# A change to a kernel

A Trainium2 kernel in Tile. Each change is traced through the code before it is run; then its result is given, and at the end why.

## The inputs

From the reference program:

~~~python
kernel_name = 'mk_seq_preln_d1_jaxref_r4_48d2ce'
~~~

The reference program's inputs, by name, type and shape:

~~~text
L0_attn_x: float32 [4, 2048, 256]
L0_attn_ln_w: float32 [256]
L0_attn_ln_b: float32 [256]
L0_attn_W_in: float32 [256, 1024]
L0_attn_conv_w: float32 [512, 1, 4]
L0_attn_conv_b: float32 [512]
L0_attn_W_xproj: float32 [512, 144]
L0_attn_W_dt: float32 [16, 512]
L0_attn_b_dt: float32 [512]
L0_attn_A_log: float32 [512, 64]
L0_attn_D: float32 [512]
L0_attn_W_out: float32 [512, 256]
L0_ffn_w_gate: int32 [768, 256]
L0_ffn_w_up: int32 [768, 256]
L0_ffn_w_down: int32 [256, 768]
~~~

## The kernel

This version passes the check below.

~~~python
import numpy as np
from contextlib import ExitStack
import concourse.bass as bass
import concourse.tile as tile
import concourse.bacc as _bacc
from concourse import mybir
from concourse.bass_utils import run_bass_kernel_spmd
from concourse.masks import make_identity
from concourse._compat import with_exitstack
F32 = mybir.dt.float32
BF16 = mybir.dt.bfloat16
I32 = mybir.dt.int32
AF = mybir.ActivationFunctionType
ALU = mybir.AluOpType
PSUM = bass.MemoryType.PSUM
DRAM = bass.MemoryType.DRAM
P = 128
T = 512
DM = 256
DI = 512
NS = 64
HID = 768
EPS = 1e-5
NSLOT = 6
EXP_LN = "natural_log_exp_and_others"
DVE_PAIRS = 3
LA = 3
C_AT = [0, 0] + [round(64 * k / 15) for k in range(1, 16)] + [64] * 16
EVAC_AT = [10, 18]
EXT_AT = 20
LOAD_AT = [15, 2, 5, 8]
RATE = 450
CLUSTER_AT = (9, 10, 11)
def layout_constants():
    sel = np.zeros((96, 16, 128), np.float32)
    for s in range(3):
        for d in range(2):
            for p in range(16):
                sel[s * 32 + d * 16 + p, p, d * 64 : (d + 1) * 64] = 1.0
    ext = np.zeros((128, 8, 32), np.float32)
    perm = np.zeros((128, 128), np.float32)
    for cg in range(4):
        for i in range(2):
            for t in range(8):
                for d in range(2):
                    c = (t % 2) * 16 + d * 8 + cg * 2 + i
                    ext[cg * 32 + i * 16 + 2 * t + d, t, c] = 1.0
                    perm[(t // 2) * 32 + c, d * 64 + (cg * 2 + i) * 8 + t] = 1.0
    return sel, ext, perm
@with_exitstack
def mamba_ffn_kernel(
    ctx: ExitStack,
    tc: tile.TileContext,
    x, ln_w, ln_b, W_in, conv_w, conv_b, W_xproj, W_dt, b_dt, A_log, Dp, W_out,
    w_gate, w_up, w_down, sel, ext, perm, out,
):
    nc = tc.nc
    B, L, _ = x.shape
    NQ = L // T
    ctx.enter_context(tc.manual_schedule())
    cp = ctx.enter_context(tc.tile_pool(name="cp", bufs=1))
    wk = ctx.enter_context(tc.tile_pool(name="wk", bufs=1))
    pd = ctx.enter_context(tc.tile_pool(name="pd", bufs=2, space=PSUM))
    pe = ctx.enter_context(tc.tile_pool(name="pe", bufs=4, space=PSUM))
    pc = ctx.enter_context(tc.tile_pool(name="pc", bufs=2, space=PSUM))
    dr = ctx.enter_context(tc.tile_pool(name="dr", bufs=2, space=DRAM))
    held = [0]
    def done():
        held[0] -= 1
    def dense_ps(name):
        held[0] += 1
        return pd.tile([P, T], F32, tag="dense", name=name)
    def w8(name):
        return wk.tile([P, 4, T], F32, tag="w8", name=name, bufs=2)
    def w4(name):
        return wk.tile([P, 2, T], F32, tag="w4", name=name, bufs=3)
    def w2(name):
        return wk.tile([P, T], F32, tag="w2", name=name, bufs=4)
    def w1(name):
        return wk.tile([P, T], BF16, tag="w1", name=name, bufs=3)
    def small(name, n):
        return wk.tile([P, n], F32, tag="sm%d" % n, name=name, bufs=4)
    nc.scalar.preload_act_table_set(EXP_LN)
    ident = cp.tile([P, P], F32, tag="ident", name="ident")
    make_identity(nc, ident)
    eps = cp.tile([P, 1], F32, tag="eps", name="eps")
    nc.vector.memset(eps, EPS)
    ring = cp.tile([P, NSLOT, 8, T], F32, tag="ring", name="ring")
    win = cp.tile([P, 2, 2 * DI], F32, tag="win", name="win")
    nc.sync.dma_start(win, W_in.rearrange("(k p) n -> p k n", p=P))
    wx = cp.tile([P, 4, 16], F32, tag="wx", name="wx")
    wxp = cp.tile([P, 4, 32], F32, tag="wxp", name="wxp")
    wbc = cp.tile([P, 4, 128], F32, tag="wbc", name="wbc")
    wxv = W_xproj.rearrange("(k p) n -> p k n", p=P)
    nc.sync.dma_start(wx, wxv[:, :, 0:16])
    nc.sync.dma_start(wbc, wxv[:, :, 16:144])
    nc.vector.memset(wxp, 0.0)
    nc.vector.tensor_copy(wxp[:, :, 0:16], wx)
    wdt = cp.tile([P, DI], F32, tag="wdt", name="wdt")
    nc.vector.memset(wdt, 0.0)
    for k in range(4):
        nc.sync.dma_start(wdt[32 * k : 32 * k + 16, :], W_dt)
    wout = cp.tile([P, 4, DM], F32, tag="wout", name="wout")
    nc.sync.dma_start(wout, W_out.rearrange("(k p) n -> p k n", p=P))
    cw = cp.tile([P, 4, 4], F32, tag="cw", name="cw")
    nc.sync.dma_start(cw, conv_w.rearrange("(k p) o t -> p k (o t)", p=P))
    cb = cp.tile([P, 4], F32, tag="cb", name="cb")
    nc.sync.dma_start(cb, conv_b.rearrange("(k p) -> p k", p=P))
    bdt = cp.tile([P, 4], F32, tag="bdt", name="bdt")
    nc.sync.dma_start(bdt, b_dt.rearrange("(k p) -> p k", p=P))
    dd = cp.tile([P, 4], F32, tag="dd", name="dd")
    nc.sync.dma_start(dd, Dp.rearrange("(k p) -> p k", p=P))
    lnw = cp.tile([P, 2], F32, tag="lnw", name="lnw")
    nc.sync.dma_start(lnw, ln_w.rearrange("(k p) -> p k", p=P))
    lnb = cp.tile([P, 2], F32, tag="lnb", name="lnb")
    nc.sync.dma_start(lnb, ln_b.rearrange("(k p) -> p k", p=P))
    selb = cp.tile([96, 16, P], BF16, tag="selb", name="selb")
    sv = sel.rearrange("k p m -> k (p m)")
    for h in range(4):
        st = w2("selst%d" % h)
        nc.sync.dma_start(st[0:96, :], sv[:, h * T : (h + 1) * T])
        nc.vector.tensor_copy(
            selb.rearrange("k p m -> k (p m)")[:, h * T : (h + 1) * T], st[0:96, :]
        )
    exs = cp.tile([P, 8, 32], F32, tag="exs", name="exs")
    nc.sync.dma_start(exs, ext)
    prm = cp.tile([P, P], F32, tag="prm", name="prm")
    nc.sync.dma_start(prm, perm)
    a2 = cp.tile([P, 2, P], F32, tag="a2", name="a2")
    al = w2("al")[:, 0:256]
    alv = al.rearrange("p (d j n) -> p j d n", d=2, j=2)
    nc.sync.dma_start(
        al.rearrange("p (k n) -> p k n", k=4), A_log.rearrange("(k p) n -> p k n", p=P)
    )
    al2 = w2("al2")[:, 0:256]
    al2v = al2.rearrange("p (j d n) -> p j d n", d=2, j=2)
    nc.vector.tensor_copy(al2v, alv)
    pa = dense_ps("pa")
    for j in range(2):
        nc.tensor.transpose(pa[:, j * P : (j + 1) * P], al2[:, j * P : (j + 1) * P], ident)
    a2f = a2.rearrange("p j n -> p (j n)")
    nc.scalar.activation(a2f, pa[:, 0:256], AF.Exp)
    nc.vector.tensor_scalar(a2f, a2f, -1.0, None, ALU.mult)
    wgu = cp.tile([P, 2, 2 * HID], F32, tag="wgu", name="wgu")
    wd = cp.tile([P, 6, DM], F32, tag="wd", name="wd")
    for m, src in enumerate((w_gate, w_up)):
        for k in range(6):
            ti = wk.tile([P, DM], I32, tag="w2", name="wi%d_%d" % (m, k), bufs=4)
            nc.sync.dma_start(ti, src[k * P : (k + 1) * P, :])
            tf = w2("wf%d_%d" % (m, k))[:, 0:DM]
            nc.vector.tensor_scalar(tf, ti, 1.0 / 127.0, None, ALU.mult)
            pw = dense_ps("pw%d_%d" % (m, k))
            for c in range(2):
                nc.tensor.transpose(
                    pw[:, c * P : (c + 1) * P], tf[:, c * P : (c + 1) * P], ident
                )
            nc.scalar.copy(
                wgu[:, :, m * HID + k * P : m * HID + (k + 1) * P],
                pw[:, 0:256].rearrange("p (c m) -> p c m", c=2),
            )
    for c in range(2):
        for k3 in range(3):
            ti = wk.tile([P, DM], I32, tag="w2", name="wdi%d_%d" % (c, k3), bufs=4)
            nc.sync.dma_start(
                ti, w_down[c * P : (c + 1) * P, k3 * DM : (k3 + 1) * DM]
            )
            tf = w2("wdf%d_%d" % (c, k3))[:, 0:DM]
            nc.vector.tensor_scalar(tf, ti, 1.0 / 127.0, None, ALU.mult)
            pw = dense_ps("pwd%d_%d" % (c, k3))
            for j in range(2):
                nc.tensor.transpose(
                    pw[:, j * P : (j + 1) * P], tf[:, j * P : (j + 1) * P], ident
                )
            nc.scalar.copy(
                wd[:, k3 * 2 : k3 * 2 + 2, c * P : (c + 1) * P],
                pw[:, 0:256].rearrange("p (j m) -> p j m", j=2),
            )
    cz = cp.tile([P, 64, 32], F32, tag="cz", name="cz")
    nc.vector.memset(cz.rearrange("p a b -> p (a b)"), 0.0)
    carry = cp.tile([P, 256], F32, tag="carry", name="carry")
    ctail = cp.tile([P, 4, 3], F32, tag="ctail", name="ctail")
    def layer_stats(src, name):
        mv = wk.tile([P, 4, 2], F32, tag="mv", name="mv" + name, bufs=2)
        for s in range(4):
            st = wk.tile([P, 6], F32, tag="bst", name="st%s%d" % (name, s), bufs=4)
            nc.vector.bn_stats(st, src[:, s, :])
            nc.vector.bn_aggr(mv[:, s, :], st)
            if s == 1:
                yield
        return mv
    def layer_scale(mv, name):
        ve = small("ve" + name, 4)
        nc.vector.tensor_scalar(ve, mv[:, :, 1], EPS, None, ALU.add)
        rs = small("rs" + name, 4)
        nc.scalar.activation(rs, ve, AF.Ln)
        nc.scalar.activation(rs, rs, AF.Exp, scale=-0.5)
        yield
        t = small("nt" + name, 4)
        nc.vector.tensor_tensor(t, rs, rs, ALU.mult)
        nc.vector.scalar_tensor_tensor(t, t, -0.5, ve, ALU.mult, ALU.mult)
        nc.vector.scalar_tensor_tensor(rs, t, 1.5, rs, ALU.add, ALU.mult)
        nm = small("nm" + name, 4)
        nc.vector.scalar_tensor_tensor(nm, mv[:, :, 0], -1.0, rs, ALU.mult, ALU.mult)
        return rs, nm
    def as_tok(t):
        return t.rearrange("p a t -> p (a t)").rearrange("p (s c) -> p s c", s=4)
    def normalise(dst, src, sc):
        rs, nm = sc
        for s in range(4):
            nc.scalar.activation(
                dst[:, s, :], src[:, s, :], AF.Identity, bias=nm[:, s : s + 1], scale=rs[:, s : s + 1]
            )
            if s == 1:
                yield
        yield
    def stream(jobs):
        pend = None
        for mms, ev in jobs:
            ps = None
            for f, cost in mms:
                if pend:
                    pend[0](pend[1])
                    done()
                    pend = None
                ps = f(ps)
                yield cost
            pend = (ev, ps)
        pend[0](pend[1])
        done()
        yield
    def transposes(src, c, name):
        def f(ps):
            ps = dense_ps("pt%s_%d" % (name, c))
            for s in range(4):
                nc.tensor.transpose(ps[:, s * P : (s + 1) * P], src[:, s, c * P : (c + 1) * P], ident)
            return ps
        return [(f, 440)]
    def project(w, o, xT, name):
        def piece(c):
            def f(ps):
                if c == 0:
                    ps = dense_ps(name)
                nc.tensor.matmul(ps, w[:, c, o : o + P], xT[:, c, :], start=(c == 0), stop=(c == 1))
                return ps
            return f
        return [(piece(0), 860), (piece(1), 860)]
    def front(F):
        nm_, b, q = F["nm"], F["b"], F["q"]
        xt = as_tok(w4("x" + nm_))
        tok = x[b, q * T : (q + 1) * T, :].rearrange("(s p) c -> p s c", p=P)
        nc.sync.dma_start(xt, tok)
        for _ in range(3):
            yield
        mv = yield from layer_stats(xt, "a" + nm_)
        sc = yield from layer_scale(mv, "a" + nm_)
        xn = as_tok(w4("xn" + nm_))
        yield from normalise(xn, xt, sc)
        mv = yield from layer_stats(xn, "b" + nm_)
        sc = yield from layer_scale(mv, "b" + nm_)
        nc.vector.tensor_tensor(xt, xt, xn, ALU.add)
        rsum = dr.tile([P, 4, DM], F32, tag="rsum", name="rsum" + nm_)
        nc.sync.dma_start(rsum, xt)
        yield
        yield from normalise(xn, xn, sc)
        xnT = w4("xnT" + nm_)
        def ev_t(c):
            def ev(ps):
                nc.scalar.activation(
                    xnT[:, c, :], ps, AF.Identity, bias=lnb[:, c : c + 1], scale=lnw[:, c : c + 1]
                )
            return ev
        yield from stream([(transposes(xn, c, "f" + nm_), ev_t(c)) for c in range(2)])
        u = w8("u" + nm_)
        xis = {}
        def conv(k):
            xi = xis.pop(k)
            for j in range(3):
                nc.vector.scalar_tensor_tensor(
                    u[:, k, :], xi[:, j : j + T], cw[:, k, j : j + 1], u[:, k, :], ALU.mult, ALU.add
                )
            nc.vector.tensor_copy(ctail[:, k, :], xi[:, T : T + 3])
        def ev_x(k):
            def ev(ps):
                if k:
                    conv(k - 1)
                xi = wk.tile([P, T + 3], F32, tag="xi", name="xi%s_%d" % (nm_, k), bufs=1)
                xis[k] = xi
                if q == 0:
                    nc.vector.memset(xi[:, 0:3], 0.0)
                else:
                    nc.vector.tensor_copy(xi[:, 0:3], ctail[:, k, :])
                nc.scalar.copy(xi[:, 3 : T + 3], ps)
                nc.scalar.activation(
                    u[:, k, :], ps, AF.Identity, bias=cb[:, k : k + 1], scale=cw[:, k, 3:4]
                )
            return ev
        szs = []
        def ev_z(k):
            def ev(ps):
                if k == 0:
                    conv(3)
                if k % 2 == 0:
                    szs.append(w4("sz%s_%d" % (nm_, k)))
                nc.scalar.copy(szs[k // 2][:, k % 2, :], ps)
            return ev
        jobs = [(project(win, k * P, xnT, "pi%s_%d" % (nm_, k)), ev_x(k)) for k in range(4)]
        jobs += [(project(win, DI + k * P, xnT, "pz%s_%d" % (nm_, k)), ev_z(k)) for k in range(4)]
        yield from stream(jobs)
        yield -1
        nc.scalar.activation(u, u, AF.Silu)
        for h in range(2):
            nc.scalar.activation(szs[h], szs[h], AF.Silu)
        nc.scalar.preload_act_table_set(EXP_LN)
        yield
        szd = dr.tile([P, 4, T], F32, tag="szd", name="szd" + nm_)
        qd = dr.tile([P, 4, T], F32, tag="qd", name="qd" + nm_)
        b2 = wk.tile([P, T], F32, tag="b2", name="b2" + nm_, bufs=2)
        c2 = wk.tile([P, T], F32, tag="c2", name="c2" + nm_, bufs=1)
        dtr = w2("dtr" + nm_)
        def mm_bc(k):
            def f(ps):
                if k == 0:
                    ps = dense_ps("pb" + nm_)
                nc.tensor.matmul(ps, wbc[:, k, :], u[:, k, :], start=(k == 0), stop=(k == 3))
                return ps
            return f
        def ev_bc(ps):
            nc.scalar.copy(b2[0:64, :], ps[0:64, :])
            nc.scalar.copy(c2[64:128, :], ps[64:128, :])
            nc.sync.dma_start(b2[64:128, :], b2[0:64, :])
            nc.sync.dma_start(c2[0:64, :], c2[64:128, :])
        def mm_dt(ps):
            ps = dense_ps("pdt" + nm_)
            for k in range(4):
                nc.tensor.matmul(
                    ps[32 * k : 32 * k + 32, :], wxp[:, k, :], u[:, k, :], start=True, stop=True
                )
            return ps
        def ev_dt(ps):
            nc.scalar.copy(dtr, ps)
        yield from stream(
            [([(mm_dt, 940)], ev_dt), ([(mm_bc(k), 860) for k in range(4)], ev_bc)]
        )
        dusc = dr.tile([DI, T], F32, tag="dusc", name="dusc" + nm_)
        dsc = dr.tile([3, DI, T], BF16, tag="dsc", name="dsc" + nm_)
        for k in range(4):
            pv = dense_ps("pv%s_%d" % (nm_, k))
            nc.tensor.matmul(pv, wdt[:, k * P : (k + 1) * P], dtr, start=True, stop=True)
            yield 860
            e = w2("e%s_%d" % (nm_, k))
            nc.scalar.activation(e, pv, AF.Abs, bias=bdt[:, k : k + 1])
            r = w2("r%s_%d" % (nm_, k))
            nc.scalar.activation(r, pv, AF.Relu, bias=bdt[:, k : k + 1])
            done()
            nc.scalar.activation(e, e, AF.Exp, scale=-1.0)
            yield
            yield
            w = w2("w%s_%d" % (nm_, k))
            nc.vector.tensor_scalar(w, e, 1.0, None, ALU.add)
            nc.vector.scalar_tensor_tensor(e, w, -1.0, e, ALU.add, ALU.subtract)
            yield
            yield
            nc.scalar.activation(w, w, AF.Ln)
            yield
            nc.vector.tensor_tensor(w, w, e, ALU.subtract)
            nc.vector.tensor_tensor(r, r, w, ALU.add)
            nc.vector.tensor_tensor(w, r, u[:, k, :], ALU.mult)
            nc.sync.dma_start(dusc[k * P : (k + 1) * P, :], w)
            yield
            yield
            hi = w1("hi%s_%d" % (nm_, k))
            nc.scalar.copy(hi, r)
            nc.vector.tensor_tensor(e, r, hi, ALU.subtract)
            yield
            yield
            mid = w1("mid%s_%d" % (nm_, k))
            nc.scalar.copy(mid, e)
            lo = w1("lo%s_%d" % (nm_, k))
            nc.vector.tensor_tensor(lo, e, mid, ALU.subtract)
            for i, part in enumerate((hi, mid, lo)):
                nc.sync.dma_start(dsc[i, k * P : (k + 1) * P, :], part)
        F.update(b2=b2, c2=c2, dusc=dusc, dsc=dsc)
        for k in range(4):
            qq = w2("qq%s_%d" % (nm_, k))
            nc.vector.scalar_tensor_tensor(
                qq, u[:, k, :], dd[:, k : k + 1], szs[k // 2][:, k % 2, :], ALU.mult, ALU.mult
            )
            nc.sync.dma_start(qd[:, k, :], qq)
            if k % 2 == 1:
                nc.sync.dma_start(szd[:, k - 1 : k + 1, :], szs[k // 2])
            yield
        F.update(rsum=rsum, szd=szd, qd=qd)
    def y_half(F, hf):
        nm_ = F["nm"]
        if hf == 0:
            F["y2"] = w8("y2" + nm_)
        y2 = F["y2"]
        for rh in range(2):
            py = dense_ps("py%s_%d_%d" % (nm_, hf, rh))
            for r in range(4):
                nc.tensor.matmul(
                    py[:, r * P : (r + 1) * P], F["yt"][:, rh * 4 + r, :], prm, start=True, stop=True
                )
            yv = y2.rearrange("p (d h) t -> p d h t", d=2)[:, :, hf, rh * 256 : (rh + 1) * 256]
            yv4 = yv.rearrange("p d (r t) -> p d r t", r=4)
            for w, d_ in enumerate((F["szd"], F["qd"])):
                t_ = wk.tile([P, T], F32, tag="yl", name="yl%s_%d_%d_%d" % (nm_, hf, rh, w), bufs=1)
                nc.sync.dma_start(
                    t_.rearrange("p (d t) -> p d t", d=2),
                    d_.rearrange("p (d h) t -> p d h t", d=2)[:, :, hf, rh * 256 : (rh + 1) * 256],
                )
                for n in range(4):
                    yield 220 if w == 0 else 0
                if w == 0:
                    nc.vector.tensor_tensor(
                        yv4,
                        py.rearrange("p (r d t) -> p d r t", r=4, d=2),
                        t_.rearrange("p (d r t) -> p d r t", d=2, r=4),
                        ALU.mult,
                    )
                    done()
                else:
                    nc.vector.tensor_tensor(yv, yv, t_.rearrange("p (d t) -> p d t", d=2), ALU.add)
    def back(F):
        nm_ = F["nm"]
        y2 = F["y2"]
        x1 = as_tok(w4("x1" + nm_))
        nc.sync.dma_start(x1, F["rsum"])
        def mm_tok(w, src, h, s2, k0, k1, kn, name):
            def f(ps):
                if s2 == 0 and k0 == 0:
                    ps = dense_ps(name)
                s = h * 2 + s2
                for k in range(k0, k1):
                    nc.tensor.matmul(
                        ps[:, s2 * DM : (s2 + 1) * DM],
                        src(k)[:, s * P : (s + 1) * P],
                        w[:, k, :],
                        start=(k == 0),
                        stop=(k == kn - 1),
                    )
                return ps
            return (f, 430 * (k1 - k0))
        def ev_add(h):
            def ev(ps):
                xv = x1[:, h * 2 : h * 2 + 2, :]
                nc.vector.tensor_tensor(xv, xv, ps.rearrange("p (s c) -> p s c", s=2), ALU.add)
            return ev
        yield from stream(
            [
                (
                    [
                        mm_tok(wout, lambda k: y2[:, k, :], h, s2, k0, k0 + 2, 4, "po%s_%d" % (nm_, h))
                        for s2 in range(2)
                        for k0 in (0, 2)
                    ],
                    ev_add(h),
                )
                for h in range(2)
            ]
        )
        mv = yield from layer_stats(x1, "c" + nm_)
        sc = yield from layer_scale(mv, "c" + nm_)
        xn = as_tok(w4("x1n" + nm_))
        yield from normalise(xn, x1, sc)
        xT = w4("x1T" + nm_)
        def ev_t(c):
            def ev(ps):
                nc.scalar.copy(xT[:, c, :], ps)
            return ev
        yield from stream([(transposes(xn, c, "b" + nm_), ev_t(c)) for c in range(2)])
        hma = w8("hma" + nm_)
        hmb = w4("hmb" + nm_)
        hms = [hma[:, k, :] for k in range(4)] + [hmb[:, k, :] for k in range(2)]
        def ev_g(k):
            def ev(ps):
                nc.scalar.copy(hms[k], ps)
            return ev
        def ev_u(k):
            def ev(ps):
                nc.vector.tensor_tensor(hms[k], hms[k], ps, ALU.mult)
            return ev
        yield from stream(
            [(project(wgu, k * P, xT, "pg%s_%d" % (nm_, k)), ev_g(k)) for k in range(6)]
        )
        yield -1
        nc.scalar.activation(hma, hma, AF.Silu)
        nc.scalar.activation(hmb, hmb, AF.Silu)
        nc.scalar.preload_act_table_set(EXP_LN)
        yield from stream(
            [(project(wgu, HID + k * P, xT, "pu%s_%d" % (nm_, k)), ev_u(k)) for k in range(6)]
        )
        yield from stream(
            [
                (
                    [
                        mm_tok(wd, lambda k: hms[k], h, s2, k0, k0 + 2, 6, "pf%s_%d" % (nm_, h))
                        for s2 in range(2)
                        for k0 in (0, 2, 4)
                    ],
                    ev_add(h),
                )
                for h in range(2)
            ]
        )
        tok = out[F["b"], F["q"] * T : (F["q"] + 1) * T, :].rearrange("(s p) c -> p s c", p=P)
        nc.sync.dma_start(tok, x1)
        yield
    def fill_cz(F):
        c2v = F["c2"].rearrange("p (k i t) -> p k i t", i=2, t=8)
        czv = cz.rearrange("p (k i) (j t d) -> p k i j t d", i=2, j=2, d=2)
        for d in range(2):
            for i in range(2):
                nc.vector.tensor_copy(
                    czv[d * 64 : (d + 1) * 64, :, i, i, :, d],
                    c2v[d * 64 : (d + 1) * 64, :, i, :],
                )
    seq = []
    for b in range(B):
        for q in range(NQ):
            seq.append({"nm": "%d_%d" % (b, q), "b": b, "q": q})
    NG = len(seq) * 16
    groups = {}
    mdone = set()
    def place(G):
        F, g = seq[G // 16], G % 16
        s0 = (2 * G) % NSLOT
        return F, g, s0
    def load_delta(G):
        F, g, s0 = place(G)
        stk = wk.tile([96, T], BF16, tag="stk", name="stk%d" % G, bufs=3)
        dv = F["dsc"].rearrange("s (d p) t -> s d p t", d=2)
        nc.sync.dma_start(stk, dv[:, :, g * 16 : (g + 1) * 16, :])
        groups[G] = stk
    def load_du(G, a):
        F, g, s0 = place(G)
        duv = F["dusc"].rearrange("(d p) t -> d p t", d=2)
        src = duv[:, g * 16 + a : g * 16 + a + 4, :].rearrange("d p t -> d (p t)")
        nc.sync.dma_start(
            ring[:, s0 + a // 8, a % 8 : a % 8 + 4, :].rearrange("p a t -> p (a t)"),
            src[:, None, :].to_broadcast([2, 64, 4 * T]),
        )
    def load_group(G):
        load_delta(G)
        for a in range(0, 16, 4):
            load_du(G, a)
    def mult_once(G, k, eng):
        if G < NG and (G, k) not in mdone:
            mdone.add((G, k))
            a0, a1 = ((0, DVE_PAIRS), (DVE_PAIRS, 4), (4, 8), (8, 12), (12, 16))[k]
            mult(G, eng, a0, a1)
    def mult(G, eng, a0, a1):
        F, g, s0 = place(G)
        a = a0
        while a < a1:
            m = min(4 - a % 4, a1 - a)
            v = ring[:, s0 + a // 8, a % 8 : a % 8 + m, :]
            eng.tensor_tensor(v, v, F["b2"][:, None, :].to_broadcast([P, m, T]), ALU.mult)
            a += m
    aps = {}
    def delta_mm(i):
        G, p = i // 16, i % 16
        if G >= NG:
            return
        pp = pe.tile([P, T], F32, tag="exp", name="pp%d" % i)
        nc.tensor.matmul(pp, selb[:, p, :], groups[G], start=True, stop=True)
        aps[i] = pp
    def exp_step(i):
        G, p = i // 16, i % 16
        if G >= NG:
            return
        idx = (G % 16) * 16 + p
        nc.scalar.activation(aps[i], aps[i], AF.Exp, scale=a2f[:, idx : idx + 1])
    def scan_step(i):
        G, p = i // 16, i % 16
        F, g, s0 = place(G)
        idx = g * 16 + p
        v = ring[:, s0 + p // 8, p % 8, :]
        init = 0.0 if F["q"] == 0 else carry[:, idx : idx + 1]
        nc.vector.tensor_tensor_scan(v, aps.pop(i), v, init, ALU.mult, ALU.add)
    def carry_out(G):
        F, g, s0 = place(G)
        nc.vector.tensor_copy(
            carry[:, g * 16 : (g + 1) * 16].rearrange("p (s a) -> p s a", s=2),
            ring[:, s0 : s0 + 2, :, T - 1],
        )
    con = {}
    def contract(G, step):
        F, g, s0 = place(G)
        hv = ring[:, s0 : s0 + 2].rearrange("p s a t -> p (s a) t")
        if step == 0 and g == 0:
            fill_cz(F)
        for n in range(C_AT[step], C_AT[step + 1]):
            r8, k = n // 8, n % 8
            hb, r = r8 // 4, r8 % 4
            if n % 32 == 0:
                con["pm%d" % hb] = pc.tile([P, 4, P], F32, tag="pm", name="pm%d_%d" % (G, hb))
            cg, i = k % 4, k // 4
            blk = r8 * 8 + cg * 2 + i
            nc.tensor.matmul(
                con["pm%d" % hb][cg * 32 : cg * 32 + 32, r, :],
                cz[:, blk, :],
                hv[:, :, blk * 8 : blk * 8 + 8],
                start=(i == 0),
                stop=(i == 1),
            )
        if step in EVAC_AT:
            hb = EVAC_AT.index(step)
            if hb == 0:
                con["mm"] = wk.tile([P, 8, 16, 8], F32, tag="mm", name="mm%d" % G, bufs=1)
            nc.scalar.copy(
                con["mm"][:, hb * 4 : hb * 4 + 4].rearrange("p r a t -> p (r a t)"),
                con["pm%d" % hb].rearrange("p r m -> p (r m)"),
            )
        if step == EXT_AT:
            con["ext"] = (G, con["mm"])
        if step >= EXT_AT and con.get("ext", (None,))[0] == G and (held[0] <= 1 or step == 31):
            mm = con.pop("ext")[1]
            ex = dense_ps("ex%d" % G)
            con["ex"] = (G, step, ex)
            for jl in range(2):
                for jh in range(4):
                    nc.tensor.matmul(
                        ex[jh * 32 : jh * 32 + 32, 0:P],
                        exs[:, jh * 2 + jl, :],
                        mm[:, :, :, jh * 2 + jl],
                        start=(jl == 0),
                        stop=(jl == 1),
                    )
        if "ex" in con and con["ex"][0] == G and (step >= con["ex"][1] + 2 or step == 31):
            ex = con.pop("ex")[2]
            if g % 8 == 0:
                F["yt"] = wk.tile([P, 8, P], F32, tag="yt", name="yt%d" % G, bufs=1)
            nc.scalar.copy(
                F["yt"][:, :, (g % 8) * 16 : (g % 8) * 16 + 16],
                ex[:, 0:P].rearrange("p (r a) -> p r a", r=8),
            )
            done()
            if g % 8 == 7:
                urgent.append(y_half(F, g // 8))
                if g == 15:
                    work.append(back(F))
                    n = G // 16 + 2
                    if n < len(seq):
                        work.append(front(seq[n]))
    work = []
    held[0] = 0
    late = [0]
    urgent = []
    stat = [[0, 0], [0, 0]]
    on_urgent = [False]
    wait = [False]
    now = [0, 0]
    credit = [0]
    def dense_step(force=False):
        if not force:
            credit[0] = min(credit[0] + RATE, 3 * RATE)
            if credit[0] < 0:
                return
        while urgent or work:
            if not urgent:
                on_urgent[0] = False
            if urgent and (on_urgent[0] or held[0] <= 1):
                on_urgent[0] = True
                src = urgent
            else:
                src = work
            try:
                if src is work and wait[0]:
                    if not force and now[1] not in CLUSTER_AT:
                        return
                    wait[0] = False
                    mult_once(now[0] + 1, 0, nc.vector)
                    mult_once(now[0] + 1, 4, nc.vector)
                cst = next(src[0]) or 0
                if cst < 0:
                    wait[0], cst = True, 0
                credit[0] -= cst
                stat[src is urgent][0] += 1
                stat[src is urgent][1] += cst
                return
            except StopIteration:
                src.pop(0)
                on_urgent[0] = False
    for _ in front(seq[0]):
        pass
    load_group(0)
    load_group(1)
    for k in range(5):
        mult_once(0, k, nc.gpsimd)
    mult_once(1, 1, nc.gpsimd)
    for i in range(LA):
        delta_mm(i)
    exp_step(0)
    exp_step(1)
    if len(seq) > 1:
        work.append(front(seq[1]))
    for G in range(NG + 2):
        for p in range(16):
            i = G * 16 + p
            if G < NG:
                delta_mm(i + LA)
                exp_step(i + 2)
                scan_step(i)
                if p == 15:
                    carry_out(G)
            if 0 < G <= NG:
                contract(G - 1, p)
            if 1 < G:
                contract(G - 2, p + 16)
            if p == LOAD_AT[0] and 1 < G + 2 < NG:
                if (G + 2) % 16 == 0:
                    while "dsc" not in seq[(G + 2) // 16]:
                        late[0] += 1
                        dense_step(True)
                load_delta(G + 2)
                load_du(G + 2, 0)
                mult_once(G + 2, 1, nc.gpsimd)
            if p in LOAD_AT[1:] and G + 1 < NG:
                k = LOAD_AT.index(p)
                if G > 0:
                    load_du(G + 1, 4 * k)
                if k < 3:
                    mult_once(G + 1, 1 + k, nc.gpsimd)
            if p == 12:
                mult_once(G + 1, 4, nc.gpsimd)
                mult_once(G + 1, 0, nc.vector)
            now[0], now[1] = G, p
            dense_step()
    while urgent or work:
        dense_step(True)
    print("late", late, stat)
def kernel(
    L0_attn_x, L0_attn_ln_w, L0_attn_ln_b, L0_attn_W_in, L0_attn_conv_w, L0_attn_conv_b,
    L0_attn_W_xproj, L0_attn_W_dt, L0_attn_b_dt, L0_attn_A_log, L0_attn_D, L0_attn_W_out,
    L0_ffn_w_gate, L0_ffn_w_up, L0_ffn_w_down,
):
    arrays = [
        L0_attn_x, L0_attn_ln_w, L0_attn_ln_b, L0_attn_W_in, L0_attn_conv_w, L0_attn_conv_b,
        L0_attn_W_xproj, L0_attn_W_dt, L0_attn_b_dt, L0_attn_A_log, L0_attn_D, L0_attn_W_out,
        L0_ffn_w_gate, L0_ffn_w_up, L0_ffn_w_down,
    ]
    arrays = [np.ascontiguousarray(a) for a in arrays] + list(layout_constants())
    nc = _bacc.Bacc("TRN2", target_bir_lowering=False, num_devices=1)
    aps = []
    ins = {}
    for i, a in enumerate(arrays):
        name = "in%d" % i
        aps.append(
            nc.dram_tensor(name, a.shape, mybir.dt.from_np(a.dtype), kind="ExternalInput").ap()
        )
        ins[name] = a
    o = nc.dram_tensor("out", L0_attn_x.shape, F32, kind="ExternalOutput").ap()
    with tile.TileContext(nc) as tc:
        mamba_ffn_kernel(tc, *aps, o)
    r = run_bass_kernel_spmd(nc, [ins], core_ids=[0])
    return r.results[0]["out"]
~~~

## The check

Each version is built for the chip and then run in the instruction-level simulator with its race detector on. The run must end, and the outputs must be finite and agree with the reference within bounds. A version can fail by a data race, a semaphore race, a deadlock, NaN or inf, wrong values, a read of memory that it has not written, or a refusal by the build. The simulator fills memory that was never written with NaN and refuses most reads of bytes that still belong to an earlier tile. Tile gives a tile its slot at its first write; tiles of one tag take their slots in the order in which the code first writes them, while other ready work may be reordered; a deadlock over slots is found when the kernel is built.

## Change 1, to the kernel above

~~~diff
--- before.py
+++ after.py
@@ -30,13 +30,14 @@
 EXT_AT = 20
 LOAD_AT = [15, 2, 5, 8]
 RATE = 450
-CLUSTER_AT = (9, 10, 11)
+CLUSTER_AT = (12, 13)
 def layout_constants():
-    sel = np.zeros((96, 16, 128), np.float32)
-    for s in range(3):
-        for d in range(2):
-            for p in range(16):
-                sel[s * 32 + d * 16 + p, p, d * 64 : (d + 1) * 64] = 1.0
+    sel = np.zeros((128, 4, 128), np.float32)
+    for j in range(4):
+        for s in range(3):
+            for d in range(2):
+                for p in range(4):
+                    sel[j * 32 + s * 8 + d * 4 + p, p, d * 64 : (d + 1) * 64] = 1.0
     ext = np.zeros((128, 8, 32), np.float32)
     perm = np.zeros((128, 128), np.float32)
     for cg in range(4):
@@ -114,14 +115,10 @@
     nc.sync.dma_start(lnw, ln_w.rearrange("(k p) -> p k", p=P))
     lnb = cp.tile([P, 2], F32, tag="lnb", name="lnb")
     nc.sync.dma_start(lnb, ln_b.rearrange("(k p) -> p k", p=P))
-    selb = cp.tile([96, 16, P], BF16, tag="selb", name="selb")
-    sv = sel.rearrange("k p m -> k (p m)")
-    for h in range(4):
-        st = w2("selst%d" % h)
-        nc.sync.dma_start(st[0:96, :], sv[:, h * T : (h + 1) * T])
-        nc.vector.tensor_copy(
-            selb.rearrange("k p m -> k (p m)")[:, h * T : (h + 1) * T], st[0:96, :]
-        )
+    selb = cp.tile([P, 4, P], BF16, tag="selb", name="selb")
+    st = w2("selst")
+    nc.sync.dma_start(st, sel.rearrange("k p m -> k (p m)"))
+    nc.vector.tensor_copy(selb.rearrange("k p m -> k (p m)"), st)
     exs = cp.tile([P, 8, 32], F32, tag="exs", name="exs")
     nc.sync.dma_start(exs, ext)
     prm = cp.tile([P, P], F32, tag="prm", name="prm")
@@ -187,13 +184,17 @@
             nc.vector.bn_aggr(mv[:, s, :], st)
             if s == 1:
                 yield
-        return mv
-    def layer_scale(mv, name):
         ve = small("ve" + name, 4)
         nc.vector.tensor_scalar(ve, mv[:, :, 1], EPS, None, ALU.add)
+        yield
+        yield
+        return mv, ve
+    def layer_scale(stats, name):
+        mv, ve = stats
         rs = small("rs" + name, 4)
         nc.scalar.activation(rs, ve, AF.Ln)
         nc.scalar.activation(rs, rs, AF.Exp, scale=-0.5)
+        yield
         yield
         t = small("nt" + name, 4)
         nc.vector.tensor_tensor(t, rs, rs, ALU.mult)
@@ -249,7 +250,7 @@
         xt = as_tok(w4("x" + nm_))
         tok = x[b, q * T : (q + 1) * T, :].rearrange("(s p) c -> p s c", p=P)
         nc.sync.dma_start(xt, tok)
-        for _ in range(3):
+        for _ in range(8):
             yield
         mv = yield from layer_stats(xt, "a" + nm_)
         sc = yield from layer_scale(mv, "a" + nm_)
@@ -279,20 +280,27 @@
                     u[:, k, :], xi[:, j : j + T], cw[:, k, j : j + 1], u[:, k, :], ALU.mult, ALU.add
                 )
             nc.vector.tensor_copy(ctail[:, k, :], xi[:, T : T + 3])
-        def ev_x(k):
-            def ev(ps):
-                if k:
-                    conv(k - 1)
-                xi = wk.tile([P, T + 3], F32, tag="xi", name="xi%s_%d" % (nm_, k), bufs=1)
+        def halo(k):
+            if k not in xis:
+                xi = wk.tile([P, T + 3], F32, tag="xi", name="xi%s_%d" % (nm_, k), bufs=2)
                 xis[k] = xi
                 if q == 0:
                     nc.vector.memset(xi[:, 0:3], 0.0)
                 else:
                     nc.vector.tensor_copy(xi[:, 0:3], ctail[:, k, :])
+            return xis[k]
+        halo(0)
+        def ev_x(k):
+            def ev(ps):
+                xi = halo(k)
                 nc.scalar.copy(xi[:, 3 : T + 3], ps)
                 nc.scalar.activation(
                     u[:, k, :], ps, AF.Identity, bias=cb[:, k : k + 1], scale=cw[:, k, 3:4]
                 )
+                if k:
+                    conv(k - 1)
+                if k < 3:
+                    halo(k + 1)
             return ev
         szs = []
         def ev_z(k):
@@ -341,9 +349,11 @@
         yield from stream(
             [([(mm_dt, 940)], ev_dt), ([(mm_bc(k), 860) for k in range(4)], ev_bc)]
         )
-        dusc = dr.tile([DI, T], F32, tag="dusc", name="dusc" + nm_)
-        dsc = dr.tile([3, DI, T], BF16, tag="dsc", name="dsc" + nm_)
-        for k in range(4):
+        F.update(b2=b2, c2=c2, dusc=[], dsc=[])
+        for n, k in enumerate((0, 2, 1, 3)):
+            if n % 2 == 0:
+                dusc = dr.tile([2, P, T], F32, tag="dusc%d" % (n // 2), name="dusc%s_%d" % (nm_, n))
+                dsc = dr.tile([3, 2, P, T], BF16, tag="dsc%d" % (n // 2), name="dsc%s_%d" % (nm_, n))
             pv = dense_ps("pv%s_%d" % (nm_, k))
             nc.tensor.matmul(pv, wdt[:, k * P : (k + 1) * P], dtr, start=True, stop=True)
             yield 860
@@ -365,21 +375,25 @@
             nc.vector.tensor_tensor(w, w, e, ALU.subtract)
             nc.vector.tensor_tensor(r, r, w, ALU.add)
             nc.vector.tensor_tensor(w, r, u[:, k, :], ALU.mult)
-            nc.sync.dma_start(dusc[k * P : (k + 1) * P, :], w)
+            nc.sync.dma_start(dusc[n % 2], w)
             yield
             yield
             hi = w1("hi%s_%d" % (nm_, k))
             nc.scalar.copy(hi, r)
+            yield
             nc.vector.tensor_tensor(e, r, hi, ALU.subtract)
             yield
             yield
             mid = w1("mid%s_%d" % (nm_, k))
             nc.scalar.copy(mid, e)
+            yield
             lo = w1("lo%s_%d" % (nm_, k))
             nc.vector.tensor_tensor(lo, e, mid, ALU.subtract)
             for i, part in enumerate((hi, mid, lo)):
-                nc.sync.dma_start(dsc[i, k * P : (k + 1) * P, :], part)
-        F.update(b2=b2, c2=c2, dusc=dusc, dsc=dsc)
+                nc.sync.dma_start(dsc[i, n % 2], part)
+            if n % 2 == 1:
+                F["dusc"].append(dusc)
+                F["dsc"].append(dsc)
         for k in range(4):
             qq = w2("qq%s_%d" % (nm_, k))
             nc.vector.scalar_tensor_tensor(
@@ -403,24 +417,24 @@
                 )
             yv = y2.rearrange("p (d h) t -> p d h t", d=2)[:, :, hf, rh * 256 : (rh + 1) * 256]
             yv4 = yv.rearrange("p d (r t) -> p d r t", r=4)
+            ld = []
             for w, d_ in enumerate((F["szd"], F["qd"])):
-                t_ = wk.tile([P, T], F32, tag="yl", name="yl%s_%d_%d_%d" % (nm_, hf, rh, w), bufs=1)
+                t_ = wk.tile([P, T], F32, tag="yl", name="yl%s_%d_%d_%d" % (nm_, hf, rh, w), bufs=2)
                 nc.sync.dma_start(
                     t_.rearrange("p (d t) -> p d t", d=2),
                     d_.rearrange("p (d h) t -> p d h t", d=2)[:, :, hf, rh * 256 : (rh + 1) * 256],
                 )
-                for n in range(4):
-                    yield 220 if w == 0 else 0
-                if w == 0:
-                    nc.vector.tensor_tensor(
-                        yv4,
-                        py.rearrange("p (r d t) -> p d r t", r=4, d=2),
-                        t_.rearrange("p (d r t) -> p d r t", d=2, r=4),
-                        ALU.mult,
-                    )
-                    done()
-                else:
-                    nc.vector.tensor_tensor(yv, yv, t_.rearrange("p (d t) -> p d t", d=2), ALU.add)
+                ld.append(t_)
+            for n in range(6):
+                yield 150
+            nc.vector.tensor_tensor(
+                yv4,
+                py.rearrange("p (r d t) -> p d r t", r=4, d=2),
+                ld[0].rearrange("p (d r t) -> p d r t", d=2, r=4),
+                ALU.mult,
+            )
+            done()
+            nc.vector.tensor_tensor(yv, yv, ld[1].rearrange("p (d t) -> p d t", d=2), ALU.add)
     def back(F):
         nm_ = F["nm"]
         y2 = F["y2"]
@@ -528,14 +542,17 @@
         return F, g, s0
     def load_delta(G):
         F, g, s0 = place(G)
-        stk = wk.tile([96, T], BF16, tag="stk", name="stk%d" % G, bufs=3)
-        dv = F["dsc"].rearrange("s (d p) t -> s d p t", d=2)
-        nc.sync.dma_start(stk, dv[:, :, g * 16 : (g + 1) * 16, :])
+        stk = wk.tile([P, T], BF16, tag="stk", name="stk%d" % G, bufs=2)
+        h, r = g // 8, (g % 8) * 16
+        for j in range(4):
+            nc.sync.dma_start(
+                stk[32 * j : 32 * j + 24, :], F["dsc"][h][:, :, r + 4 * j : r + 4 * j + 4, :]
+            )
         groups[G] = stk
     def load_du(G, a):
         F, g, s0 = place(G)
-        duv = F["dusc"].rearrange("(d p) t -> d p t", d=2)
-        src = duv[:, g * 16 + a : g * 16 + a + 4, :].rearrange("d p t -> d (p t)")
+        h, r = g // 8, (g % 8) * 16 + a
+        src = F["dusc"][h][:, r : r + 4, :].rearrange("d p t -> d (p t)")
         nc.sync.dma_start(
             ring[:, s0 + a // 8, a % 8 : a % 8 + 4, :].rearrange("p a t -> p (a t)"),
             src[:, None, :].to_broadcast([2, 64, 4 * T]),
@@ -563,7 +580,10 @@
         if G >= NG:
             return
         pp = pe.tile([P, T], F32, tag="exp", name="pp%d" % i)
-        nc.tensor.matmul(pp, selb[:, p, :], groups[G], start=True, stop=True)
+        r = 32 * (p // 4)
+        nc.tensor.matmul(
+            pp, selb[r : r + 24, p % 4, :], groups[G][r : r + 24, :], start=True, stop=True
+        )
         aps[i] = pp
     def exp_step(i):
         G, p = i // 16, i % 16
@@ -710,7 +730,7 @@
                 contract(G - 2, p + 16)
             if p == LOAD_AT[0] and 1 < G + 2 < NG:
                 if (G + 2) % 16 == 0:
-                    while "dsc" not in seq[(G + 2) // 16]:
+                    while not seq[(G + 2) // 16].get("dsc"):
                         late[0] += 1
                         dense_step(True)
                 load_delta(G + 2)
@@ -722,7 +742,7 @@
                     load_du(G + 1, 4 * k)
                 if k < 3:
                     mult_once(G + 1, 1 + k, nc.gpsimd)
-            if p == 12:
+            if p == 14:
                 mult_once(G + 1, 4, nc.gpsimd)
                 mult_once(G + 1, 0, nc.vector)
             now[0], now[1] = G, p
~~~

### Trace

1. The hunks in order.
 - `CLUSTER_AT` becomes (12, 13).
 - `sel` and `selb` become [128, 4, 128], with rows j*32 + s*8 + d*4 + p. One staging tile `st` replaces four.
 - `layer_stats` now makes `ve` and returns a pair; `layer_scale` unpacks it; yields are added.
 - `xi` gets bufs=2, and `halo` fills its first three columns ahead of time.
 - `dusc`/`dsc` become two DRAM tiles each (tags `dusc0`, `dusc1`, `dsc0`, `dsc1`), with k order 0, 2, 1, 3.
 - `yl` gets bufs=2 and both loads come before the yields.
 - `stk` becomes [P, T] with bufs=2, filled by four DMAs.
 - `delta_mm` uses 24 rows at 32*(p//4).
 - The late loop tests the list, and the fallback multiplies move to p == 14.

2. Selector against stack. `stk[32 * j : 32 * j + 24, :]` takes `F["dsc"][h][:, :, r + 4 * j : r + 4 * j + 4, :]`, shape [3, 2, 4, 512], so 24 rows in order s*8 + d*4 + p. `sel` has its one at exactly that row for p%4. For p = 0: r = 0, rows 0–23, slot 0. For p = 6: r = 32, slot 2, channel 4*1+2 = 6. For p = 15: r = 96, slot 3, channel 15. The sum hi+mid+lo is the same three terms. Rows 24–31 of each quadrant of `stk` are never written; does anything read them? `groups[G][r : r + 24, :]` stops before them.

3. Legality of the matmul. Both operands start at 0, 32, 64 or 96 with K = 24. The Trainium skill's TensorE page allows row tile positions 0/32/64/96 matching the operand start. Its PSUM page warns that different row tiles must not write one bank at the same time. Each `pp` is [128, 512] fp32, one bank, from a four-slot pool. `pp` i and i+4 share a bank with different row tiles, but the slot passes only after `scan_step(i)` has read it, and that scan depends on matmul i. Ordered.

4. `stk` with two slots. `load_delta(G + 2)` is issued at p = 15 of G. The last read of `stk` G is `delta_mm(i + LA)` with p + 3 = 15, at p = 12. At p = 13, 14, 15 the reads are of G+1. So stk G+2 takes the slot of stk G, whose readers already stand earlier in the code, and G+1 keeps the other slot. For G = 0: groups 0 and 1 preloaded, group 2 loaded at p = 15. No cycle.

5. DRAM split. The old index was channel d*256 + g*16 + p. With h = g//8 that is d*256 + h*128 + (g%8)*16 + p, so block k = 2d + h. Tile 0 receives n=0 → k=0 and n=1 → k=2, which is d=0,1 for h=0. Tile 1 receives k=1 and k=3. `r = (g % 8) * 16 + a` matches. For g = 15, a = 12: r = 124, rows 124–127, in bounds.

6. List entry present at use? The late loop stops once `dsc[0]` exists. Group g = 8 needs `F["dsc"][1]`. From g = 0's load to g = 8's load lie 128 dense steps. The remaining two k trips have 12 yields each, and one y_half adds 12; even with credit pauses this is well under 128. `front` stands ahead of the next `back` in `work`. The entry is there. `b2` and `c2` are written by `ev_bc` before `F.update`.

7. `halo`. Slot A: `halo(0)`. ev_x(0) fills it, no conv, `halo(1)` takes B. ev_x(1): fills B, `conv(0)` pops and reads A, writes `ctail[:, 0, :]`, then `halo(2)` takes A after its last reader. ev_x(3): fills xi 3, `conv(2)`; `ev_z(0)` runs `conv(3)`. Does a halo read `ctail` already overwritten by this tile? `halo(k)` always precedes `conv(k)`, the only writer of that column block. At q = 0 a memset stands in, so unwritten `ctail` is never read. `u[:, k-1, :]` was written by the earlier activation.

8. Statistics. First-write order within `sm4` remains ve, rs, nt, nm, four slots; the next `ve` follows the last use of the old one. Only one of `front`/`back` runs at a time. All three callers pass the pair through.

9. y_half. Both `yl` tiles are loaded before either read; slots A and B are freed by the two vector operations before the next rh loads. `py` is now held across all six yields, and `done()`, then the next `dense_ps`, happen in one `next`, so with a work tile held stays 2 for about 12 steps. Can `ex` be forced at step 31 while held is 2, making a third tile in two `pd` slots? The y_half begins right after `ex` is evacuated, normally at step 22, p = 6, and its 13th call falls near p = 2–4 of the next iteration; the next `ex` has p = 4 to 15. Even a start at p = 15 ends near p = 11–13. `ex` finds held at 1 or less.

10. Multiplies. The load of pairs 12–15 of G+1 is issued at p = 8, before a cluster step at 12 or the fallback at 14; the scans start 16 steps after p = 0. During a forced late loop at p = 15 the keys are already in `mdone`.

11. Space in bytes per partition. `cp`: ring 98304, wgu 12288, win 8192, cz 8192, wd 6144, wout 4096, wbc and wdt 4096, selb, exs, a2, carry 4096, ident, prm, wxp 1536, wx 256, small ones 180: 147380. `wk`: w8 16384, w4 12288, w2 8192, w1 3072, xi 4120, b2 4096, c2 2048, yl 4096, stk 2048, mm 4096, yt 4096, statistics 224: 64760. Total 212140; 32-byte rounding adds 276, giving 212416. Growth over the old version is 32 bytes: selb −3072, stk −1024, xi +2080, yl +2048. It fits by about 400.

12. No fault was met. The riskiest new access is the 24-row matmul at row 96 reading a partly written `stk`; `groups[G][r : r + 24, :]` keeps it to written rows, and the slot of two is safe by the p = 12 last read. The margin in SBUF is thin but positive. The forecast is a pass.

Verdict before the run: it passes the check (chance of passing: 85 in 100).

### Result

The version passed the check.

## Why change 1 passed

A near version deadlocked:

~~~text
DeadlockException: Deadlock detected!
Tile xi0_0_2_368 (needed by I-369, InstMemset from kernel.py::288) is waiting for a slot of tag 'xi' of pool 'wk' (bufs=2); all of that tag's slots are held by xi0_0_0_356, xi0_0_1_361.
Tile pz0_0_0_396 (needed by I-397, InstMatmult from kernel.py::244) is waiting for a slot of tag 'dense' of pool 'pd' (bufs=2); all of that tag's slots are held by pi0_0_2_376, pi0_0_3_387.
If the tiles on a line above must be live at the same time, raise bufs= for their tag or give some of them another tag.
  line 774, in kernel: with tile.TileContext(nc) as tc:
~~~

From that version to this one:

~~~diff
--- before.py
+++ after.py
@@ -294,6 +294,4 @@
             def ev(ps):
                 xi = halo(k)
-                if k < 3:
-                    halo(k + 1)
                 nc.scalar.copy(xi[:, 3 : T + 3], ps)
                 nc.scalar.activation(
@@ -302,4 +300,6 @@
                 if k:
                     conv(k - 1)
+                if k < 3:
+                    halo(k + 1)
             return ev
         szs = []
~~~

The easiest place to break is the two-slot tag `xi`. `halo` writes the first three columns of the next tile early, and that first write takes a slot. In `ev_x(1)` the slots are held by xi 0 and xi 1, and the last reader of xi 0 is `conv(0)`, run as `conv(k - 1)`. In the passing version `conv(k - 1)` stands before `halo(k + 1)`. The last read of xi 0 therefore precedes the memset of xi 2, which takes its slot.

The near version puts `halo(k + 1)` right after `xi = halo(k)`, before `conv(k - 1)`. The message names the wait: `xi0_0_2_368`, needed by I-369, an InstMemset, waits while `xi0_0_0_356` and `xi0_0_1_361` hold both slots. For q == 0 that memset is the one in `halo`. The reads that would free xi 0 are vector instructions written after it, and this kernel's `tc.manual_schedule()` keeps each engine's instructions in the written order.

The second line likely follows: `ev_x(2)` cannot fill xi 2, so `pi0_0_2_376` and `pi0_0_3_387` keep both `dense` slots and `pz0_0_0_396` waits.

The deciding rule, a slot at first write, comes from the check's text and the message. The near version was refused while building, so no program reached a chip.

The trace in hindsight. The forecast was right. Step 7 decided it: it runs `ev_x(1)` in code order, with `conv(0)` reading slot A and "then `halo(2)` takes A after its last reader", which is the order the near version broke. Recounted: 12 yields per k trip, 128 steps between the loads for g = 0 and g = 8, and 212416 bytes with rounding, about 400 under about 212,800. The result settles the doubts on SBUF space, on two `stk` slots, on two `pd` slots while `py` is held, and on the second `dsc` entry being present, for the shapes run. It does not settle the 24-row matmuls at the four row positions on a chip; that is not run.

To carry over. Under `tc.manual_schedule()`, when a change first-writes the next tile of a two-slot tag early, check that the last read of one of the two tiles that hold its slots stands before that write in code order, above all when both are on the same engine.
